# A change to a kernel

A Trainium2 kernel in raw Bass. Each change is traced through the code before it is run; then its result is given, and at the end why.

## The inputs

From the reference program:

~~~python
kernel_name = 'mk_adaln_d1_jaxref_r8_f4a0f6'
~~~

The reference program's inputs, by name, type and shape:

~~~text
L0_attn_x: float32 [2, 1024, 256]
L0_attn_Wq: float32 [256, 2048]
L0_attn_bq: float32 [2048]
L0_attn_Wk: float32 [256, 2048]
L0_attn_bk: float32 [2048]
L0_attn_Wv: float32 [256, 2048]
L0_attn_bv: float32 [2048]
L0_attn_Wo: float32 [2048, 256]
L0_attn_bo: float32 [256]
L0_ffn_wq_gate: int32 [704, 256]
L0_ffn_s_gate: float32 [704]
L0_ffn_wq_up: int32 [704, 256]
L0_ffn_s_up: float32 [704]
L0_ffn_wq_down: int32 [256, 704]
L0_ffn_s_down: float32 [256]
L0_c: float32 [2, 256]
L0_wmod: float32 [256, 1536]
~~~

## The kernel

This version passes the check below. Parts that the changes do not touch are left out, as marked.

~~~python
from contextlib import ExitStack
import numpy as np
import concourse.bass as bass
from concourse import mybir
F32 = mybir.dt.float32
F32R = mybir.dt.float32r
BF16 = mybir.dt.bfloat16
I32 = mybir.dt.int32
ALU = mybir.AluOpType
ACT = mybir.ActivationFunctionType
AX = mybir.AxisListType.X
P = 128
BATCH, SEQ, DIM = 2, 1024, 256
HEADS, DH = 16, 128
# ... lines 15 to 17 left out
KT = DIM // P
NQ = SEQ // P
NTT = TOK // P
CH = 512
NCH = TOK // CH
HM = (HID + P - 1) // P
HLAST = HID - (HM - 1) * P
FULL = HM - 1
PAIRS = HEADS // 2
UNITS = 2 * BATCH
# ... lines 28 to 30 left out
SCALE = DH ** -0.5
# ... lines 32 to 34 left out
COL_BQ, COL_BK, COL_BV = 0, HEADS, 2 * HEADS
COL_C = 3 * HEADS
COL_SG = COL_C + BATCH * KT
COL_SU = COL_SG + HM
COL_SD = COL_SU + HM
NCOLS = COL_SD + KT
SROWS = NCOLS - COL_SG
MOD_SA, MOD_CA, MOD_SB, MOD_CB, MOD_GA, MOD_GB = (KT * j for j in range(6))
LATE_PAIRS = [(which, p) for p in range(HM // 2) for which in range(2)]
DOWN_PAIRS = HM // 2
GU = 8
# ... lines 46 to 63 left out
T_GROUPS = [0 if s in SIDE_STEPS else (t + 4) // 4 for s, t in enumerate(ORDER)]
T_UNIT = sum(T_GROUPS)
def first_group(u, step):
    here = T_GROUPS if u != ALL_UNITS - 1 else [(t + 4) // 4 for t in ORDER]
    return sum(here[:step])
# ... lines 69 to 107 stand in the diff
        make:W10- turn:3.1 turn:4.0 make:W11- scores:6 make:D1 turn:5.0 scores:7 make:D2 turn:5.1""",
    SCALAR_PLAN: """out:K0+ exp:7- turn:6.0- exp:0 out:Q0+ turn:7.0- turn:7.1- high:P0- turn:0.0 exp:1 exp:2
        high:P1- turn:1.0 turn:1.1 exp:3 turn:2.0 exp:4 gated:0 out:D0 turn:3.0
        exp:5 turn:3.1 turn:4.0 out:D1 exp:6 turn:5.0 out:D2 turn:5.1""",
    VECTOR_PLAN: """largest:3 max:0 turn:6.0- turn:7.0- turn:7.1- max:1 low:P0- max:2 turn:0.0 moments:0
        low:P1- max:3 sum:W00- turn:1.0 width:X max:4 turn:1.1 turn:2.0 sum:W01- max:5 turn:3.0 sum:W10- turn:3.1 turn:4.0
        sum:W11- max:6 max:7 turn:5.0 turn:5.1"""}
ENDING = {
    TENSOR_PLAN: """turn:6.0- turn:7.0- turn:7.1- make:P0- make:P1- xn2:0 xn2:1 make:W00- make:W01- make:W10- make:W11-
        xn2:2 xn2:3 ffn:0 ffn:1 ffn:2 ffn:3 ffn:4 ffn:5""",
    SCALAR_PLAN: """exp:7- turn:6.0- turn:7.0- turn:7.1- silu_table:0 high:P0- normal:0 normal:1 normal:2 normal:3
        normal:4 normal:5 normal:6 normal:7 high:P1- h2out:0 h2out:1 h2out:2 silu:0 h2out:3 silu:1 gu:0 silu:2 gu:1 silu:3 gu:2
# ... lines 120 to 128 stand in the diff
    plan = last.get(u, {}).get(plan, plan)
    for token in plan.split():
        what, name = token.rstrip("+-").split(":")
        v = u + {"+": 1, "-": -1}.get(token[-1], 0)
        if what == "split":
            which = "QKVO".index(name)
            n = v // UNITS + (which != WO)
            if v % UNITS == (0 if which == WO else 2) and n < PAIRS and v < ALL_UNITS:
                out.append((what, which, n))
        elif name[0] in "LDXB":
            kind = {"L": "late", "D": "down", "X": "width", "B": "bias"}[name[0]]
            out.append((what, v, (kind, int(name[1:] or 0))))
        elif what in ("float", "largest", "moments", "newton", "normal", "ffn", "silu", "gu", "xn", "xout", "xlow",
                      "gates", "bias", "gated", "xn2", "h2out", "silu_table", "mods"):
            out.append((what, v, (int(name),)))
        elif name[0] in "KQ":
# ... lines 145 to 148 left out
        elif what in ("side", "back"):
# ... lines 150 to 165 left out
FIRST_QK = [("qk", 0, 1, 0), ("qk", 0, 0, 0), ("qk", 0, 1, 1), ("qk", 0, 0, 1)]
FIRST_V = [("v", 0, 0), ("v", 0, 1)]
BEFORE_LOOP = FIRST_QK + FIRST_V + [piece for what, _, piece in unit_plan(TENSOR_PLAN, 0) if what == "make"]
PIECES = FIRST_QK + FIRST_V + [piece for u in range(ALL_UNITS + 1) for what, _, piece in unit_plan(TENSOR_PLAN, u)
                               if what == "make"]
PIECE_AT = {piece: n for n, piece in enumerate(PIECES)}
RANK = {piece: sum(other[0] == piece[0] for other in PIECES[:n]) for piece, n in PIECE_AT.items()}
PER_PASS = {"qk": 4 * UNITS, "v": 2 * UNITS, "pv": 2 * UNITS, "wo": 4 * UNITS, "gate": 0, "bias": 0, "late": 0, "down": 0, "width": 0}
PIECES_PER_PASS = sum(PER_PASS.values())
class Span:
# ... lines 176 to 180 left out
    def count(self, n, per_round):
        return n if self.i is None else self.i * per_round + (n - per_round)
    def pieces(self, piece):
        return self.count(PIECE_AT[piece] + 1, PIECES_PER_PASS)
    def rank(self, piece, more=0):
        return self.count(RANK[piece] + more, PER_PASS[piece[0]])
    def bank(self, piece):
        return PIECE_AT[piece] % 2
    def before(self, piece):
        n = PIECE_AT[piece]
        return PIECES[n - 2] if n >= 2 else None
    def tiles(self, u, step):
        return self.count(u * NQ + step, TILES)
    def passes(self, n):
# ... lines 195 to 200 stand in the diff
        return self.count((u + 1) * each, UNITS * each)
def unit_batch(u):
    return u // 2 % BATCH
def build(nc, x, wq, bq, wk, bk, wv, bv, wo, bo, wq_gate, s_gate, wq_up, s_up, wq_down, s_down, c, wmod,
          cos, sin, out):
    with ExitStack() as ctx:
        def sem(name):
            return ctx.enter_context(nc.semaphore(name))
        base = (nc.sbuf_base + 31) // 32 * 32
        KB = 1024
        A_HTH, A_HTL, A_Y = 0, 16 * KB, 32 * KB
        A_QK, A_V, A_PT = 48 * KB, 80 * KB, 112 * KB
        A_W, A_ROPE, A_RAW, A_P, A_SMALL = 148 * KB, 172 * KB, 188 * KB, 194 * KB, 194 * KB + 512 * P_BLOCKS
# ... lines 214 to 216 left out
        def at(name, offset, shape, dt):
            return nc.alloc_sbuf_tensor_at(name, shape, dt, offset=base + offset)
# ... lines 219 to 221 left out
            small_at[0] += (size + 31) // 32 * 32
            return t
        hT_hi = at("hT_hi", A_HTH, [P, KT, TOK], F32R)
        hT_lo = at("hT_lo", A_HTL, [P, KT, TOK], F32R)
# ... lines 226 to 231 stand in the diff
        pT_lo = at("pT_lo", A_PT + 18 * KB, [P, NQ + 1, CH], F32R)
        w_hi = at("w_hi", A_W, [P, 3, KT, 2 * DH], F32R)
        w_lo = at("w_lo", A_W + 6 * KB, [P, 3, KT, 2 * DH], F32R)
        wo_hi = at("wo_hi", A_WO, [P, 2, DIM], F32R)
        wo_lo = at("wo_lo", A_WO + 2 * KB, [P, 2, DIM], F32R)
        o_hi = at("o_hi", A_O, [P, 2, CH], F32R)
        o_lo = at("o_lo", A_O + 4 * KB, [P, 2, CH], F32R)
        cos_sb = at("cos_sb", A_ROPE, [P, SEQ], F32)
        sin_sb = at("sin_sb", A_ROPE + 4 * KB, [P, SEQ], F32)
        straight = at("straight", A_ROPE + 8 * KB, [P, 2, CH], F32)
        swapped = at("swapped", A_ROPE + 12 * KB, [P, 2, CH], F32)
# ... lines 243 to 250 left out
        cols = small("cols", [P, NCOLS], F32)
        bq_s = small("bq_s", [P, HEADS], F32)
# ... lines 253 to 310 left out
        largest = small("largest", [P, 7], F32)
# ... lines 312 to 318 left out
        ps_r = ctx.enter_context(nc.psum_tensor("ps_r", [P, 2, CH], F32))
# ... lines 320 to 330 left out
        raw_ready = [sem(f"raw_{x}_ready") for x in ("wq", "wk", "wv", "wo")]
# ... lines 332 to 337 left out
        mod_ready = sem("mod_ready")
# ... lines 339 to 349 left out
        w_hi_ready = [sem(f"{x}_hi_ready") for x in ("wq", "wk", "wv", "wo")]
        w_ready = [sem(f"{x}_ready") for x in ("wq", "wk", "wv", "wo")]
        scores_ready = sem("scores_ready")
        max_ready = sem("max_ready")
        exp_ready = sem("exp_ready")
# ... lines 355 to 360 stand in the diff
        side_hi_ready = {t: sem(f"side_hi_ready{t}") for t in SIDE}
        side_ready = {t: sem(f"side_ready{t}") for t in SIDE}
        piece_made = sem("piece_made")
        y_added = sem("y_added")
        straight_ready = sem("straight_ready")
        swapped_ready = [sem(f"swapped_ready{n}") for n in range(2)]
        first_swapped = [sem(f"first_swapped{n}") for n in range(4)]
        rotated = sem("rotated")
        qk_sum = sem("qk_sum")
        qk_hi_ready = sem("qk_hi_ready")
        qk_ready = sem("qk_ready")
# ... lines 372 to 416 left out
        w_buffers = [(w_raw[:, j, :, :], w_hi[:, j, :, :], w_lo[:, j, :, :]) for j in range(3)]
# ... lines 418 to 428 left out
        def rope_buffers(piece):
            return (straight_b, swapped_b) if piece in FIRST_QK[2:] else (straight, swapped)
# ... lines 431 to 454 left out
        def _(sp):
            def load_w(j, n):
# ... lines 457 to 460 left out
                sp.dma_start(w_buffers[j][0], src).then_inc(raw_ready[j], 16)
            def load_x(n):
                sp.dma_start(x_in[:, 4 * n:4 * n + 4, :], x_t[:, 4 * n:4 * n + 4, :]).then_inc(x_ready[n], 16)
            def load_mod(j, part, done):
                sp.dma_start(wmod_a[:, :, j, :], wmod_t[:, :, part, :]).then_inc(done, 16)
            sp.dma_start(c_rows[:, :], c.rearrange("b (k p) -> (b k) p", p=P)).then_inc(c_ready, 16)
# ... lines 467 to 477 left out
            sp.dma_start(cos_sb[:, :], cos).then_inc(tables_ready, 16)
            sp.dma_start(sin_sb[:, :], sin).then_inc(tables_ready, 16)
# ... lines 480 to 482 left out
            for j, part in enumerate((2, 5)):
                sp.dma_start(wmod_g[:, :, j, :], wmod_t[:, :, part, :]).then_inc(wmod_b_ready, 16)
            sp.wait_ge(zeroed, 1)
            for src, r0 in ((s_gate, 0), (s_up, HM)):
                sp.dma_start(s_rows[r0:r0 + HM - 1, :], src[0:(HM - 1) * P].rearrange("(m p) -> m p", p=P))\
                    .then_inc(s_rows_ready, 16)
                sp.dma_start(s_rows[r0 + HM - 1:r0 + HM, 0:HLAST],
                             src[(HM - 1) * P:HID].rearrange("(a p) -> a p", a=1)).then_inc(s_rows_ready, 16)
            sp.dma_start(s_rows[2 * HM:SROWS, :], s_down.rearrange("(k p) -> k p", p=P)).then_inc(s_rows_ready, 16)
            def swap_halves(ps, piece):
# ... lines 493 to 498 stand in the diff
                        .then_inc(first_swapped[RANK[piece]] if piece in FIRST_QK else swapped_ready[q], 16)
            def move_squares(ps, u, step):
                t = ORDER[step]
                sp.wait_ge(squares_ready, ps.sides(u, step, 1))
                sp.dma_start(side_out[SIDE.index(t)], squares[:, 0:(t + 1) * P]).then_inc(side_written[t], 16)
            def move_back(ps, u, step):
                t = ORDER[step]
                sp.wait_ge(side_written[t], ps.units_done(u, 16))
                dst = side_p[SIDE_SLOT[t]][:, 0:(t + 1) * P].rearrange("p (i f) -> p i f", i=P // SQUARE)
                src = side_out[SIDE.index(t)].rearrange("(i p) (j f) -> j p i f", p=SQUARE, j=P // SQUARE)
                for j in range(P // SQUARE):
                    sp.dma_start(dst[j * SQUARE:j * SQUARE + SQUARE, :, :], src[j]).then_inc(side_landed[t], 16)
            def run(ps):
                for u in ps.units:
# ... lines 513 to 520 left out
                    if n < PAIRS and u % UNITS == 1:
                        for j, shared in ((WK, WK), (WQ, WQ), (WV, WO)):
                            sp.wait_ge(w_ready[shared], ps.passes(n))
                            load_w(j, ps.passes(n))
                    if n < PAIRS and u % UNITS == 2:
                        sp.wait_ge(w_ready[WV], ps.passes(n + 1))
# ... lines 527 to 531 left out
            sp.dma_start(wo_all[:, :, :], wo_t).then_inc(wo_all_ready, 16)
            sp.wait_ge(w_ready[WV], 1)
# ... lines 534 to 537 left out
            sp.wait_ge(piece_made, PIECE_AT[("qk", ALL_UNITS - 3, 0, 1)] + 1)
            for n, src in enumerate((wq_gate, wq_up)):
                sp.dma_start(int_main[n][:, :, :], src[0:4 * P, :].rearrange("(m p) d -> p m d", p=P))\
                    .then_inc(ints_ready[n], 16)
                sp.dma_start(int_rest[:, n, 0, :], src[4 * P:5 * P, :]).then_inc(ints_ready[2], 16)
                sp.dma_start(int_rest[0:HLAST, n, 1, :], src[5 * P:HID, :]).then_inc(ints_ready[2], 16)
            run(Span(ALL_UNITS - 3, ALL_UNITS - 2))
            for j in range(4):
                sp.wait_ge(w_ready[j], PAIRS)
            down_src = wq_down.rearrange("(k p) h -> p k h", p=P)
            sp.dma_start(int_down[:, :, 0:HID], down_src).then_inc(ints_ready[3], 16)
            sp.dma_start(int_down[:, :, HID:HM * P], down_src[:, :, FULL * P:HID]).then_inc(ints_ready[3], 16)
            run(Span(ALL_UNITS - 2, ALL_UNITS - 1))
            def load_x2(n):
                sp.dma_start(x2[:, 4 * n:4 * n + 4, :], x_t[:, 4 * n:4 * n + 4, :]).then_inc(x2_in_ready[n], 16)
            sp.wait_ge(scores_ready, (ALL_UNITS - 1) * NQ)
            load_x2(0)
            load_x2(1)
            sp.wait_ge(scores_ready, ALL_UNITS * NQ)
            load_x2(2)
            load_x2(3)
            for first, size in OUT_TILES:
                sp.wait_ge(out_ready, first + size)
                sp.dma_start(out_t[:, first:first + size, :], y[:, first:first + size, :]).then_inc(stored, 16)
            sp.wait_ge(stored, 16 * len(OUT_TILES))
        @block.gpsimd
        def _(pool):
            pool.memset(s_rows[:, :], 0.0).then_inc(zeroed, 1)
            pool.memset(largest[:, :], 0.0).then_inc(largest_cleared, 1)
# ... lines 567 to 570 left out
                               pattern=[[-1, P]], channel_multiplier=1).then_inc(consts_ready, 1)
            pool.affine_select(out=mask_wide[:, SEQ - P:SEQ], in_=mask_wide[:, SEQ - P:SEQ], compare_op=ALU.is_ge,
                               fill=MASKED, base=0, pattern=[[-1, P]], channel_multiplier=1).then_inc(mask_ready, 1)
            def w_low(j, n):
                raw, hi, lo = w_buffers[j]
# ... lines 576 to 594 stand in the diff
                    pool.wait_ge(hT_ready, GROUPS4)
                pool.wait_ge(side_hi_ready[t], ps.units_done(u))
                pool.tensor_tensor(turned_at(t, 0, t + 1)(pT_lo).rearrange("p k (i c) -> p k i c", c=SQUARE), from_squares(side_p[SIDE_SLOT[t]], t)[:, t::-1, :, :],
# ... lines 598 to 604 stand in the diff
                buf = rope_buffers(piece)[1][:, n % 2, :]
                pool.wait_ge(first_swapped[n], 32)
                pool.tensor_tensor(buf, buf, sin_sb[:, piece[3] * CH:piece[3] * CH + CH], ALU.mult).then_inc(rotated, 1)
            def run(ps):
                for what, x, piece in ps.work(POOL_PLAN):
                    if what == "rotate":
                        rotate(ps, piece)
                    elif what == "low":
                        qk_low(ps, piece)
                    elif what == "side":
# ... lines 615 to 628 left out
            def add_rows(n, chain):
# ... lines 630 to 632 left out
                pool.tensor_tensor(x2[part], x2[part], y[part], ALU.add).then_inc(x2_ready, 1)
            def gate_wo():
                hi, lo = wo_hi[:, 1, :], wo_lo[:, 1, :]
                pool.wait_ge(piece_made, PIECE_AT[("wo", ALL_UNITS - 3, 1, 1)] + 1)
                pool.tensor_tensor(gated[:, :], hi.bitcast(F32), lo.bitcast(F32), ALU.add).then_inc(pool_chain, 1)
                pool.wait_ge(pool_chain, 5)
                pool.tensor_tensor(gated[:, :], gated[:, :], g_row[0][:, 1, :], ALU.mult).then_inc(gated_ready, 1)
            def gate_wo_low():
                pool.wait_ge(gated_hi_ready, 1)
                pool.tensor_tensor(wo_lo[:, 1, :], gated[:, :], wo_hi[:, 1, :].bitcast(F32), ALU.subtract).then_inc(wo_gated, 1)
# ... lines 643 to 658 left out
            def h2_low(n):
                pool.wait_ge(h2_hi_ready, n + 1)
                part = (slice(None), n % KT, slice(n // KT * CH, n // KT * CH + CH))
                pool.tensor_tensor(hT_lo[part], h2_at(n), hT_hi[part].bitcast(F32), ALU.subtract).then_inc(h2_ready, 1)
# ... lines 663 to 676 left out
            for n in range(NCH * HM - 2):
# ... lines 678 to 683 left out
                low = gu_lo[:, n % GU, :]
                if size == HLAST:
                    low = gu_hi[HLAST:P, n % GU, :]
                    pool.wait_ge(gu_split, n)
                pool.tensor_tensor(low, gu_at(n, size), gu_hi[0:size, n % GU, :].bitcast(F32), ALU.subtract)\
                    .then_inc(gu_split, 1)
                if size == HLAST:
                    pool.wait_ge(gu_split, n + 1)
        @block.scalar
# ... lines 693 to 710 stand in the diff
                                     ps_r[:, ps.bank(piece), :].rearrange("p (b n) -> p b n", b=BATCH), ACT.Copy)\
                    .then_inc(g_ready, 1)
            def qk_high(ps, piece):
# ... lines 714 to 720 stand in the diff
                nc.scalar.activation(v_hi[:, pb % BATCH, 2 * j:2 * j + 2, :],
                                     ps_r[:, ps.bank(piece), :].rearrange("p (t n) -> p t n", t=2),
                                     ACT.Copy).then_inc(v_hi_ready, 1)
            def o_high(ps, piece):
                act.wait_ge(piece_made, ps.pieces(piece))
                nc.scalar.activation(o_hi[:, piece[2], :], ps_r[:, ps.bank(piece), :], ACT.Copy).then_inc(o_hi_ready, 1)
            def col_out(first, size, n, src):
                act.wait_ge(cols_turned, n)
                nc.scalar.activation(cols[:, first:first + size], src[:, 0:size], ACT.Copy).then_inc(cols_ready, 1)
            def mod_out(n, src):
                first, last = ((MOD_SA, MOD_SB), (MOD_SB, MOD_GB + KT))[n]
                nc.scalar.activation(mod[:, first:last, :], src[:, 0:(last - first) * BATCH].rearrange("p (j b) -> p j b", b=BATCH),
                                     ACT.Copy).then_inc(mod_ready, 1)
# ... lines 734 to 745 left out
            def h_out(n):
# ... lines 747 to 752 left out
                nc.scalar.activation(hT_hi[:, k, n // KT * CH:n // KT * CH + CH], src, ACT.Identity, bias=shift,
                                     scale=gain).then_inc(hhi_ready, 1)
            col_out(COL_C, BATCH * KT, 1, ps_s[:, 0, COLS_BANK[0]:SEQ])
            act.wait_ge(cols_ready, 1)
            nc.scalar.activation(tanh_c[:, :], cols[:, COL_C:COL_SG], ACT.Tanh, scale=0.5).then_inc(tanh_ready, 1)
# ... lines 758 to 833 left out
            def down_out(ps, piece):
                n, bank = piece[1], ps.bank(piece)
# ... lines 836 to 838 left out
            def normal(t):
                act.wait_ge(rstd2_ready, t // 8 + 1)
                nc.scalar.activation(xn2[t // 4][:, t % 4, :], x2[:, t, :], ACT.Identity, bias=shift_x2[:, t:t + 1],
                                     scale=rstd[:, t:t + 1]).then_inc(xn2_ready, 1)
            def h2_parts(n, src):
# ... lines 844 to 846 left out
                nc.scalar.activation(hT_hi[:, k, n // KT * CH:n // KT * CH + CH], src, ACT.Identity, bias=shift,
                                     scale=gain).then_inc(h2_hi_ready, 1)
# ... lines 849 to 853 left out
            def gate_silu(n):
# ... lines 855 to 859 left out
                nc.scalar.activation(silu_g[0:size, n % 2, :], ps_s[0:size, n % 2, 0:CH], ACT.Silu,
                                     scale=cols[0:size, COL_SG + m:COL_SG + m + 1])\
# ... lines 862 to 926 left out
        def _(dve):
# ... lines 928 to 943 left out
            def spreads(last, tiles):
# ... lines 945 to 949 left out
                nc.vector.tensor_scalar(var[:, part], mv[:, part, 1], EPS, None, ALU.add).then_inc(var_ready, 1)
# ... lines 951 to 967 left out
            nc.vector.tensor_scalar(silu_c[:, :], silu_c[:, :], 0.5, None, ALU.mult).then_inc(silu_ready, 1)
            norm(x_in, lambda t: xn[:, t, :], range(NTT // 2), lambda n: dve.wait_ge(x_ready[n], 16), xn_ready)
            def gains(n):
                part = (slice(None), slice((MOD_CA, MOD_CB)[n], (MOD_CA, MOD_CB)[n] + KT), slice(None))
                dve.wait_ge(mod_ready, n + 1)
                nc.vector.tensor_scalar(mod[part], mod[part], 1.0, None, ALU.add).then_inc(gain_ready, 1)
            gains(0)
            dve.wait_ge(cols_ready, 2)
            nc.vector.tensor_scalar(bq_s[:, :], cols[:, COL_BQ:COL_BQ + HEADS], SCALE, None, ALU.mult).then_inc(bq_ready, 1)
            def h_low(n):
                dve.wait_ge(hhi_ready, n + 1)
# ... lines 979 to 984 stand in the diff
                    dve.wait_ge(x_ready[2 + n // 2], 16)
                    for t in range(NTT // 2 + 2 * n, NTT // 2 + 2 * n + 4):
                        last = nc.vector.bn_stats(bn[:, t, :], x_in[:, t, :])
                h_low(n)
            spreads(last, range(NTT // 2, NTT))
            reciprocal_roots(range(NTT // 2, NTT))
            nc.vector.scalar_tensor_tensor(shift_x2[:, late], mv[:, late, 0], -1.0, rstd[:, late], ALU.mult, ALU.mult)\
                .then_inc(shift_ready, 1)
            def qk_add(ps, piece):
                q = RANK[piece] % 2
# ... lines 995 to 1000 stand in the diff
                part = (slice(None), pb % BATCH, slice(2 * j, 2 * j + 2), slice(None))
                nc.vector.tensor_tensor(v_lo[part], ps_r[:, ps.bank(piece), :].rearrange("p (t n) -> p t n", t=2),
                                        v_hi[part].bitcast(F32), ALU.subtract).then_inc(v_ready, 1)
            def o_low(ps, piece):
                chunk = piece[2]
                dve.wait_ge(o_hi_ready, ps.rank(piece, 1))
                nc.vector.tensor_tensor(o_lo[:, chunk, :], ps_r[:, ps.bank(piece), :], o_hi[:, chunk, :].bitcast(F32),
                                        ALU.subtract).then_inc(o_ready, 1)
            def cosine(n):
                buf = rope_buffers(FIRST_QK[n])[0][:, n % 2, :]
                dve.wait_ge(first_swapped[n], 32)
                link(nc.vector.tensor_tensor(buf, buf, cos_sb[:, FIRST_QK[n][3] * CH:FIRST_QK[n][3] * CH + CH], ALU.mult))
            def first_low(n):
                _, unit, which, chunk = FIRST_QK[n]
                dve.wait_ge(qk_hi_ready, n + 1)
                hi, lo = qk_at(unit % 2, which, chunk * CH, CH)
                nc.vector.tensor_tensor(lo, rope_buffers(FIRST_QK[n])[0][:, n % 2, :], hi.bitcast(F32), ALU.subtract)\
                    .then_inc(qk_ready, 1)
# ... lines 1019 to 1037 left out
            def bias_row(ps, piece):
                dve.wait_ge(piece_made, ps.pieces(piece))
# ... lines 1040 to 1046 left out
            def gate_columns():
                gains(1)
                dve.wait_ge(cols_ready, 3)
                gates, scaled = mod[:, MOD_GA:MOD_GB + KT, :], mod[:, MOD_GB:MOD_GB + KT, :]
# ... lines 1051 to 1054 left out
                nc.vector.tensor_tensor(scaled, scaled, cols[:, COL_SD:COL_SD + KT, None].broadcast_to([P, KT, BATCH]),
                                        ALU.mult).then_inc(gates_ready, 1)
            def turn_low(ps, u, step, j):
# ... lines 1058 to 1062 left out
                nc.vector.tensor_tensor(
                    turned_at(t, k0, k1)(pT_lo),
                    ps_t[:, (first_group(u, step) + j) % 2, 0:(k1 - k0) * P].rearrange("p (k q) -> p k q", q=P),
                    turned_at(t, k0, k1)(pT_hi).bitcast(F32), ALU.subtract).then_inc(pT_ready, 1)
# ... lines 1067 to 1079 left out
            def wo_add(ps, piece):
                _, u, chunk, j = piece
# ... lines 1082 to 1088 left out
                total = y
                if u == ALL_UNITS - 1:
                    dve.wait_ge(x2_ready, 3 + chunk)
                    total = x2
# ... lines 1093 to 1133 left out
            def weights_max(which):
# ... lines 1135 to 1143 left out
                else:
                    link(nc.vector.tensor_reduce(largest[:, 6:7], f_down[:, :, :].rearrange("p k h -> p (k h)"), AX, ALU.max,
                                                 apply_absolute_value=True))
                    nc.vector.tensor_reduce(largest_of[:, :], largest[:, :], AX, ALU.max).then_inc(largest_ready, 1)
            def weights_width(ps, piece):
                dve.wait_ge(piece_made, ps.pieces(piece))
# ... lines 1150 to 1164 left out
            def do(ps, what, x, piece):
# ... lines 1166 to 1177 left out
                elif what == "width":
                    weights_width(ps, piece)
                elif what == "ffn":
                    gate_times_up(*piece)
                elif what == "xlow":
# ... lines 1183 to 1190 stand in the diff
            run(Span(0, 1))
            with dve.Fori(0, LAST) as i:
                run(Span(1, 1 + UNITS, i))
            run(Span(1 + LAST * UNITS, ALL_UNITS + 1))
            def finish(first, size, src):
                part = (slice(None), slice(first, first + size), slice(None))
                link(nc.vector.tensor_tensor(src, src, g_row[1][:, first // NQ, None, :].broadcast_to([P, size, DIM]), ALU.mult))
                ins = nc.vector.tensor_tensor(y[part], src, x2[part], ALU.add)
# ... lines 1199 to 1210 left out
            nc.vector.tensor_tensor(gu_lo[:, (last - 1) % GU, :], gu_at(last - 1, P),
                                    gu_hi[:, (last - 1) % GU, :].bitcast(F32), ALU.subtract).then_inc(gu_split, 1)
            dve.wait_ge(gu_hi_ready, last + 1)
            dve.wait_ge(gu_split, last)
            nc.vector.tensor_tensor(gu_hi[HLAST:P, last % GU, :], gu_at(last, HLAST),
                                    gu_hi[0:HLAST, last % GU, :].bitcast(F32), ALU.subtract).then_inc(gu_split, 1)
# ... lines 1217 to 1220 left out
        def _(pe):
# ... lines 1222 to 1229 left out
                if mlo is None:
                    return nc.tensor.matmul(out, slo, mhi, start=False, stop=last)
                return nc.tensor.matmul(out, shi, mlo, start=False, stop=last)
            def wait_bank(ps, piece):
                old = ps.before(piece)
                if old is None:
# ... lines 1236 to 1241 stand in the diff
                    pe.wait_ge(o_ready, ps.rank(old, 1))
                elif old[0] == "gate":
                    pe.wait_ge(g_ready, ps.rank(old, 1))
                elif old[0] == "late":
                    pe.wait_ge(late_full, old[1] + 1)
                elif old[0] == "down":
                    pe.wait_ge(down_full, old[1] + 1)
                elif old[0] == "width":
                    pe.wait_ge(wide_ready, 1)
                elif old[0] == "bias":
                    pe.wait_ge(attn_bias_ready, old[1] + 1)
                else:
                    pe.wait_ge(y_added, ps.rank(old, 2))
# ... lines 1255 to 1258 left out
            def make(ps, piece):
                wait_bank(ps, piece)
                dst = ps_r[:, ps.bank(piece), :]
                if piece[0] == "qk":
                    _, u, which, chunk = piece
                    if u % UNITS == 0 and chunk == 0:
                        pe.wait_ge(w_ready[which], ps.passes(u // UNITS + 1))
# ... lines 1266 to 1268 left out
                elif piece[0] == "v":
                    _, pb, j = piece
                    if pb == 1:
                        pe.wait_ge(hT_ready, GROUPS4 // 2 + KT * (j // 2 + 1))
                    if pb % BATCH == 0 and j == 0:
                        pe.wait_ge(w_ready[WV], ps.passes(pb // BATCH + 1))
# ... lines 1275 to 1279 left out
                elif piece[0] == "pv":
                    _, u, chunk = piece
                    b, d0 = unit_batch(u), u % 2 * DH
                    if u % 2 == 0 and chunk == 0:
                        pe.wait_ge(v_ready, ps.rank(("v", u // 2, 3), 1))
# ... lines 1285 to 1304 left out
                elif piece[0] == "down":
                    pe.wait_ge(wf_ready[3], 1)
                    for m in (2 * piece[1], 2 * piece[1] + 1):
                        for k in range(KT):
                            at_ = m % 2 * DIM + k * P
# ... lines 1310 to 1326 left out
                else:
                    _, u, chunk, j = piece
# ... lines 1329 to 1340 left out
            def scores(ps, u, step):
# ... lines 1342 to 1354 left out
            def turn(ps, u, step, j):
# ... lines 1356 to 1359 left out
                bank = (first_group(u, step) + j) % 2
# ... lines 1361 to 1364 left out
                for k in range(k0, k1):
                    at_ = (k if t < 4 else k0 + k1 - 1 - k) - k0
# ... lines 1367 to 1372 left out
            def modulation(n, dst):
                for j in ((0, 1), (2, 3, 4, 5))[n]:
                    for k in range(KT):
                        for kk in range(KT):
                            at_ = (KT * (j - 2 * n) + k) * BATCH
# ... lines 1378 to 1461 left out
            def down_part(out, t, chunk, m, wide_weights):
                slot, at_ = (chunk * HM + m) % GU, t * P
                hi, lo = gu_hi[:, slot, at_:at_ + P], gu_lo[:, slot, at_:at_ + P]
# ... lines 1465 to 1495 left out
            def gate_up_part(dst, chunk, k, weights, wide_weights):
                hi, lo = h_at(k, chunk * CH, CH)
# ... lines 1498 to 1533 left out
def rotary_tables():
    inv_freq = np.float32(1.0) / (10000.0 ** (np.arange(0, DH, 2) / DH)).astype(np.float32)
    freqs = np.arange(SEQ, dtype=np.float32)[None, :] * inv_freq[:, None]
    cos = np.cos(freqs.astype(np.float64)).astype(np.float32)
# ... lines 1538 to 1542 left out
def kernel(**inputs):
# ... lines 1544 to 1547 left out
    cos, sin = rotary_tables()
# ... lines 1549 to 1556 left out
~~~

## The check

Each version is built for the chip and then run in the instruction-level simulator with its race detector on. The run must end, and the outputs must be finite and agree with the reference within bounds. A version can fail by a data race, a semaphore race, a deadlock, NaN or inf, wrong values, a read of memory that it has not written, or a refusal by the build. The simulator fills memory that was never written with NaN and refuses most reads of bytes that still belong to an earlier tile.

## Change 1, to the kernel above

~~~diff
--- before.py
+++ after.py
@@ -69,39 +69,37 @@
 T_TOTAL = (ALL_UNITS - 1) * T_UNIT + first_group(ALL_UNITS - 1, NQ)
 WQ, WK, WV, WO = range(4)
 TENSOR_PLAN = """make:K0+ make:Q0+ scores:0 turn:6.0- turn:7.0- scores:1 scores:2 turn:7.1- make:P0- turn:0.0
-        make:P1- scores:3 make:W00- make:K1+ scores:4 make:W01- turn:2.0 make:Q1+
-        make:W10- scores:5 make:W11- make:V0 turn:4.0 scores:6 make:V1 turn:5.0 scores:7
-        turn:5.1"""
-SCALAR_PLAN = """out:K0+ exp:7- turn:6.0- exp:0 split:V out:Q0+ turn:7.0- turn:7.1- high:P0- turn:0.0 exp:1 exp:2
-        high:P1- high:K0+ high:Q0+ exp:3 out:K1+ split:K turn:2.0 exp:4 out:Q1+
-        split:Q side:1 exp:5 turn:4.0 high:V0 high:K1+ high:V1 turn:5.0 exp:6 split:O side:3 turn:5.1 high:Q1+"""
-VECTOR_PLAN = """max:0 turn:6.0- turn:7.0- turn:7.1- max:1 low:P0- add:K0+ max:2 side:1 turn:0.0 add:Q0+ low:P1- max:3
-        sum:W00- max:4 sum:W01- turn:2.0 sum:W10- side:3 max:5 sum:W11- add:K1+
-        turn:4.0 max:6 low:V0 add:Q1+ low:V1 max:7 turn:5.0 turn:5.1"""
-POOL_PLAN = """rotate:K0+ split:V rotate:Q0+ low:K0+ low:Q0+ rotate:K1+ split:K rotate:Q1+ split:Q low:K1+ side:1 low:Q1+
+        make:K1+ scores:3 make:Q1+ scores:4 make:P1- make:W00- turn:2.0 scores:5 make:W01- make:W10- turn:4.0 make:V0
+        scores:6 make:W11- make:V1 turn:5.0 scores:7 turn:5.1"""
+SCALAR_PLAN = """out:K0+ exp:7- out:Q0+ turn:6.0- exp:0 turn:7.0- turn:7.1- split:V exp:1 exp:2 high:P0- turn:0.0
+        high:K0+ out:K1+ high:Q0+ out:Q1+ exp:3 split:K exp:4 split:Q high:K1+ high:P1- turn:2.0 high:Q1+
+        side:1 exp:5 turn:4.0 high:V0 side:3 exp:6 split:O high:V1 turn:5.0 turn:5.1"""
+VECTOR_PLAN = """cos:K0+ cos:Q0+ max:0 turn:6.0- max:1 turn:7.0- max:2 turn:7.1- low:P0- side:1 turn:0.0 cos:K1+ max:3
+        cos:Q1+ max:4 side:3 low:P1- sum:W00- turn:2.0 max:5 split:Q sum:W01- sum:W10- turn:4.0 low:V0 max:6 sum:W11- low:V1
+        max:7 turn:5.0 turn:5.1"""
+POOL_PLAN = """rotate:K0+ rotate:Q0+ low:K0+ low:Q0+ split:V rotate:K1+ rotate:Q1+ split:K low:K1+ low:Q1+ side:1
         side:3 split:O"""
-SYNC_PLAN = """swap:K0+ swap:Q0+ side:1 back:1 swap:K1+ swap:Q1+ side:3 back:3"""
+SYNC_PLAN = """swap:K0+ swap:Q0+ side:1 swap:K1+ swap:Q1+ back:1 side:3 back:3"""
 PLANS_0 = {
     TENSOR_PLAN: """make:P0- make:P1- mods:1 scores:0 xn:4 make:K0+ xn:5 scores:1 make:Q0+ xn:6 xn:7 scores:2 scores:3
         make:B0 turn:0.0 make:B1 scores:4 make:K1+ turn:2.0 scores:5 make:Q1+ make:V0
         turn:4.0 scores:6 make:V1 turn:5.0 scores:7 turn:5.1""",
     SCALAR_PLAN: """exp:0 out:K0+ xout:4 xout:5 exp:1 out:Q0+ xout:6 xout:7 exp:2 turn:0.0 exp:3 high:K0+ high:Q0+
         side:1 exp:4 out:K1+ turn:2.0 out:Q1+ exp:5 turn:4.0 high:V0 high:V1 high:K1+ turn:5.0 exp:6 split:O side:3 turn:5.1 high:Q1+""",
-    VECTOR_PLAN: """max:0 max:1 xlow:4 xlow:5 max:2 side:1 max:3 add:K0+ xlow:6 xlow:7 turn:0.0 sum:B0 add:Q0+ sum:B1
-        max:4 gates:0 turn:2.0 side:3 max:5
-        turn:4.0 max:6 low:V0 add:K1+ low:V1 max:7 turn:5.0 add:Q1+ turn:5.1""",
-    POOL_PLAN: """rotate:K0+ rotate:Q0+ low:K0+ low:Q0+ rotate:K1+ rotate:Q1+ low:K1+ side:1 low:Q1+ side:3 bias:0 split:O"""}
+    VECTOR_PLAN: """max:0 cos:K0+ max:1 xlow:4 cos:Q0+ xlow:5 max:2 side:1 max:3 xlow:6 xlow:7 turn:0.0 sum:B0 sum:B1
+        max:4 gates:0 cos:K1+ turn:2.0 side:3 max:5 cos:Q1+
+        turn:4.0 max:6 low:V0 low:V1 max:7 turn:5.0 turn:5.1""",
+    POOL_PLAN: """rotate:K0+ rotate:Q0+ low:K0+ low:Q0+ rotate:K1+ rotate:Q1+ low:K1+ low:Q1+ side:1 side:3 bias:0 split:O"""}
 PLANS_30 = {
     TENSOR_PLAN: """make:K0+ make:Q0+ scores:0 turn:6.0- turn:7.0- scores:1 scores:2 turn:7.1- make:P0- turn:0.0
-        make:P1- scores:3 make:W00- make:K1+ scores:4 make:W01- turn:2.0 make:Q1+
-        make:W10- scores:5 make:W11- make:L0 make:L1 turn:4.0 scores:6 make:L2 make:L3 turn:5.0 scores:7
-        make:L4 turn:5.1 make:L5""",
-    SCALAR_PLAN: """out:K0+ exp:7- turn:6.0- exp:0 out:Q0+ turn:7.0- turn:7.1- float:3 high:P0- turn:0.0 exp:1 exp:2
-        high:P1- high:K0+ high:Q0+ exp:3 out:K1+ turn:2.0 exp:4 out:Q1+
-        side:1 exp:5 out:L0 turn:4.0 out:L1 high:K1+ out:L2 turn:5.0 out:L3 exp:6 side:3 turn:5.1 out:L4 high:Q1+ out:L5""",
-    VECTOR_PLAN: """largest:0 max:0 turn:6.0- turn:7.0- turn:7.1- max:1 low:P0- add:K0+ max:2 side:1 turn:0.0 add:Q0+ largest:1
-        low:P1- max:3 sum:W00- max:4 sum:W01- turn:2.0 sum:W10- side:3 max:5 sum:W11- add:K1+
-        turn:4.0 max:6 largest:2 add:Q1+ max:7 turn:5.0 turn:5.1"""}
+        make:K1+ scores:3 make:Q1+ scores:4 make:P1- make:W00- turn:2.0 scores:5 make:W01- make:W10- turn:4.0 make:L0 make:W11-
+        make:L1 scores:6 make:L2 make:L3 turn:5.0 scores:7 make:L4 turn:5.1 make:L5""",
+    SCALAR_PLAN: """out:K0+ exp:7- out:Q0+ turn:6.0- exp:0 turn:7.0- turn:7.1- float:3 exp:1 exp:2 high:P0- turn:0.0
+        high:K0+ out:K1+ high:Q0+ out:Q1+ exp:3 exp:4 high:K1+ high:P1- turn:2.0 high:Q1+
+        side:1 exp:5 turn:4.0 out:L0 out:L1 out:L2 turn:5.0 out:L3 exp:6 side:3 turn:5.1 out:L4 out:L5""",
+    VECTOR_PLAN: """cos:K0+ cos:Q0+ largest:0 max:0 turn:6.0- max:1 turn:7.0- max:2 turn:7.1- low:P0- side:1 turn:0.0 cos:K1+ max:3
+        cos:Q1+ max:4 side:3 low:P1- sum:W00- turn:2.0 max:5 sum:W01- sum:W10- largest:1 turn:4.0 max:6 sum:W11- largest:2 max:7
+        turn:5.0 turn:5.1"""}
 PLANS_31 = {
     TENSOR_PLAN: """make:K0+ make:Q0+ scores:0 turn:6.0- turn:7.0- scores:1 scores:2 turn:7.1- make:P0- turn:0.0
         make:P1- scores:3 turn:1.0 make:W00- make:X scores:4 turn:1.1 turn:2.0 make:W01- scores:5 make:D0 turn:3.0
@@ -120,9 +118,9 @@
         silu:4 gu:3 silu:5 gu:4""",
     VECTOR_PLAN: """turn:6.0- turn:7.0- turn:7.1- moments:1 newton:0 low:P0- low:P1- sum:W00- sum:W01-
         sum:W10- sum:W11- moments:2 ffn:0 ffn:1 moments:3 ffn:2 newton:2 ffn:3 ffn:4 ffn:5"""}
-UNIT_29 = {SCALAR_PLAN: """out:K0+ exp:7- turn:6.0- exp:0 out:Q0+ turn:7.0- turn:7.1- high:P0- turn:0.0 exp:1 float:0 exp:2
-        high:P1- high:K0+ high:Q0+ exp:3 float:1 out:K1+ turn:2.0 exp:4 out:Q1+ float:2
-        side:1 exp:5 turn:4.0 high:V0 high:K1+ high:V1 turn:5.0 exp:6 side:3 turn:5.1 high:Q1+"""}
+UNIT_29 = {SCALAR_PLAN: """out:K0+ exp:7- out:Q0+ turn:6.0- exp:0 turn:7.0- turn:7.1- exp:1 exp:2 high:P0- turn:0.0
+        high:K0+ out:K1+ high:Q0+ out:Q1+ exp:3 float:0 exp:4 high:K1+ high:P1- turn:2.0 float:1 high:Q1+
+        side:1 exp:5 turn:4.0 high:V0 float:2 side:3 exp:6 high:V1 turn:5.0 turn:5.1"""}
 def unit_plan(plan, u):
     out = []
     last = {0: PLANS_0, ALL_UNITS - 3: UNIT_29, ALL_UNITS - 2: PLANS_30, ALL_UNITS - 1: PLANS_31, ALL_UNITS: ENDING}
@@ -195,6 +193,10 @@
         return self.count(n, 1)
     def groups(self, u, step, more=0):
         return self.count(u * T_UNIT + first_group(u, step) + more, UNITS * T_UNIT)
+    def swaps(self, piece, earlier=0):
+        return self.count((RANK[piece] - 4 - earlier) // 2 * 32 + 32, PER_PASS["qk"] // 2 * 32)
+    def cosines(self, piece):
+        return self.count(RANK[piece] - 3, PER_PASS["qk"])
     def sides(self, u, step, more=0):
         return self.count(u * N_SIDE + sum(s < step for s in SIDE_STEPS) + more, UNITS * N_SIDE)
     def units_done(self, u, each=1):
@@ -226,6 +228,7 @@
         y = at("y", A_Y, [P, NTT, DIM], F32)
         qk_hi = at("qk_hi", A_QK, [P, 2, 2, SEQ], F32R)
         qk_lo = at("qk_lo", A_QK + 16 * KB, [P, 2, 2, SEQ], F32R)
+        qk_cos = at("qk_cos", A_QK + 16 * KB, [P, 2, 2, SEQ], F32)
         v_hi = at("v_hi", A_V, [P, BATCH, NQ, 2 * DH], F32R)
         v_lo = at("v_lo", A_V + 16 * KB, [P, BATCH, NQ, 2 * DH], F32R)
         pT_hi = at("pT_hi", A_PT, [P, NQ + 1, CH], F32R)
@@ -355,6 +358,7 @@
         turned = sem("turned")
         pT_hi_ready = sem("pT_hi_ready")
         pT_ready = sem("pT_ready")
+        cos_ready = sem("cos_ready")
         squares_ready = sem("squares_ready")
         side_written = {t: sem(f"side_written{t}") for t in SIDE}
         side_landed = {t: sem(f"side_landed{t}") for t in SIDE}
@@ -493,6 +497,9 @@
                 q = RANK[piece] % 2
                 src, dst = rope_buffers(piece)
                 sp.wait_ge(straight_ready, ps.rank(piece, 1))
+                if RANK[piece] >= 6:
+                    sp.nop(nofuse=True)
+                    sp.wait_ge(qk_ready, ps.rank(piece, -1))
                 half = DH // 2
                 for a, b in ((0, half), (half, 0)):
                     sp.dma_start(dst[a:a + half, q, :], src[b:b + half, q, :])\
@@ -576,19 +583,19 @@
                 pool.wait_ge(w_hi_ready[j], n + 1)
                 pool.tensor_tensor(lo, raw, hi.bitcast(F32), ALU.subtract).then_inc(w_ready[j], 1)
             def rotate(ps, piece):
-                q, chunk = RANK[piece] % 2, piece[3]
-                pool.wait_ge(swapped_ready[q], ps.count((RANK[piece] - 4) // 2 * 32 + 32, PER_PASS["qk"] // 2 * 32))
-                cs = slice(chunk * CH, chunk * CH + CH)
-                pool.tensor_tensor(swapped[:, q, :], swapped[:, q, :], sin_sb[:, cs], ALU.mult)
-                pool.tensor_tensor(straight[:, q, :], straight[:, q, :], cos_sb[:, cs], ALU.mult).then_inc(rotated, 1)
+                _, unit, which, chunk = piece
+                q = RANK[piece] % 2
+                pool.wait_ge(swapped_ready[q], ps.swaps(piece))
+                at_ = slice(chunk * CH, chunk * CH + CH)
+                pool.tensor_tensor(swapped[:, q, :], swapped[:, q, :], sin_sb[:, at_], ALU.mult).then_inc(rotated, 1)
+                pool.wait_ge(cos_ready, ps.cosines(piece))
+                pool.wait_ge(rotated, ps.rank(piece, 1))
+                pool.tensor_tensor(swapped[:, q, :], swapped[:, q, :], qk_cos[:, unit % 2, which, at_], ALU.add).then_inc(qk_sum, 1)
             def qk_low(ps, piece):
                 _, unit, which, chunk = piece
-                if piece == ("qk", 1, 1, 0):
-                    pool.wait_ge(mod_ready, 2)
                 pool.wait_ge(qk_hi_ready, ps.rank(piece, 1))
                 hi, lo = qk_at(unit % 2, which, chunk * CH, CH)
-                pool.tensor_tensor(lo, rope_buffers(piece)[0][:, RANK[piece] % 2, :], hi.bitcast(F32), ALU.subtract)\
-                    .then_inc(qk_ready, 1)
+                pool.tensor_tensor(lo, swapped[:, RANK[piece] % 2, :], hi.bitcast(F32), ALU.subtract).then_inc(qk_ready, 1)
             def side_low(ps, u, step):
                 t = ORDER[step]
                 if u == 0:
@@ -598,7 +605,6 @@
                                    turned_at(t, 0, t + 1)(pT_hi).bitcast(F32).rearrange("p k (i c) -> p k i c", c=SQUARE),
                                    ALU.subtract).then_inc(side_ready[t], 1)
             w_low(WK, 0)
-            w_low(WQ, 0)
             w_low(WV, 0)
             pool.wait_ge(tables_ready, 32)
             for n, piece in enumerate(FIRST_QK):
@@ -693,18 +699,20 @@
         def _(act):
             def w_high(j):
                 raw, hi, _ = w_buffers[j]
-                nc.scalar.activation(hi, raw, ACT.Copy).then_inc(w_hi_ready[j], 1)
+                nc.scalar.activation(hi, raw, ACT.Copy, scale=SCALE if j == WQ else 1.0).then_inc(w_hi_ready[j], 1)
             def qk_out(ps, piece):
                 _, unit, which, _ = piece
                 q = RANK[piece] % 2
                 act.wait_ge(piece_made, ps.pieces(piece))
-                if RANK[piece] >= 4:
+                if RANK[piece] >= 6:
+                    act.wait_ge(swapped_ready[q], ps.swaps(piece, 2))
+                elif RANK[piece] >= 4:
                     act.wait_ge(qk_ready, ps.rank(piece, -1))
                 act.nop(nofuse=True)
                 head = ps.count(unit // UNITS * 2 + unit % 2, 2)
                 bias = (bq_s if which == 0 else cols[:, COL_BK:COL_BK + HEADS])[:, bass.ds(head, 1)]
-                nc.scalar.activation(rope_buffers(piece)[0][:, q, :], ps_r[:, ps.bank(piece), :], ACT.Identity, bias=bias,
-                                     scale=SCALE if which == 0 else 1.0).then_inc(straight_ready, 1)
+                nc.scalar.activation(rope_buffers(piece)[0][:, q, :], ps_r[:, ps.bank(piece), :], ACT.Identity, bias=bias)\
+                    .then_inc(straight_ready, 1)
             def gate_out(ps, piece):
                 act.wait_ge(piece_made, ps.pieces(piece))
                 nc.scalar.activation(g_row[piece[1]][:, :, :],
@@ -714,7 +722,8 @@
                 _, unit, which, chunk = piece
                 act.wait_ge(qk_sum, ps.rank(piece, 1))
                 hi, _ = qk_at(unit % 2, which, chunk * CH, CH)
-                nc.scalar.activation(hi, rope_buffers(piece)[0][:, RANK[piece] % 2, :], ACT.Copy).then_inc(qk_hi_ready, 1)
+                total = rope_buffers(piece)[0] if piece in FIRST_QK else swapped
+                nc.scalar.activation(hi, total[:, RANK[piece] % 2, :], ACT.Copy).then_inc(qk_hi_ready, 1)
             def v_high(ps, piece):
                 _, pb, j = piece
                 act.wait_ge(piece_made, ps.pieces(piece))
@@ -979,6 +988,11 @@
                 part = (slice(None), n % KT, slice(n // KT * CH, n // KT * CH + CH))
                 nc.vector.tensor_tensor(hT_lo[part], h32[:, n % 4, :], hT_hi[part].bitcast(F32), ALU.subtract)\
                     .then_inc(hT_ready, 1)
+            def wq_low(n):
+                raw, hi, lo = w_buffers[WQ]
+                dve.wait_ge(w_hi_ready[WQ], n + 1)
+                nc.vector.scalar_tensor_tensor(lo, raw, SCALE, hi.bitcast(F32), ALU.mult, ALU.subtract).then_inc(w_ready[WQ], 1)
+            wq_low(0)
             late = slice(NTT // 2, NTT)
             for n in range(GROUPS4 // 2):
                 if n in (0, 2):
@@ -995,6 +1009,17 @@
                 here, there = rope_buffers(piece)
                 dve.wait_ge(rotated, ps.rank(piece, 1))
                 nc.vector.tensor_tensor(here[:, q, :], here[:, q, :], there[:, q, :], ALU.add).then_inc(qk_sum, 1)
+            def qk_cosine(ps, piece):
+                _, unit, which, chunk = piece
+                if unit == 1:
+                    dve.wait_ge(mod_ready, 2)
+                dve.wait_ge(piece_made, ps.pieces(piece))
+                dve.nop(nofuse=True)
+                head = ps.count(unit // UNITS * 2 + unit % 2, 2)
+                bias = (bq_s if which == 0 else cols[:, COL_BK:COL_BK + HEADS])[:, bass.ds(head, 1)]
+                at_ = slice(chunk * CH, chunk * CH + CH)
+                nc.vector.scalar_tensor_tensor(qk_cos[:, unit % 2, which, at_], ps_r[:, ps.bank(piece), :], bias, cos_sb[:, at_],
+                                               ALU.add, ALU.mult).then_inc(cos_ready, 1)
             def v_low(ps, piece):
                 _, pb, j = piece
                 dve.wait_ge(v_hi_ready, ps.rank(piece, 1))
@@ -1183,8 +1208,10 @@
                     h_low(*piece)
                 elif what == "gates":
                     gate_columns()
+                elif what == "split":
+                    wq_low(ps.passes(piece))
                 else:
-                    {"qk": qk_add, "v": v_low, "pv": o_low, "wo": wo_add, "bias": bias_row}[piece[0]](ps, piece)
+                    {"qk": qk_cosine, "v": v_low, "pv": o_low, "wo": wo_add, "bias": bias_row}[piece[0]](ps, piece)
             def run(ps):
                 for work in ps.work(VECTOR_PLAN):
                     do(ps, *work)
@@ -1236,6 +1263,8 @@
                     return
                 if old[0] == "qk":
                     pe.wait_ge(straight_ready, ps.rank(old, 1))
+                    if old not in FIRST_QK:
+                        pe.wait_ge(cos_ready, ps.cosines(old))
                 elif old[0] == "v":
                     pe.wait_ge(v_ready, ps.rank(old, 1))
                 elif old[0] == "pv":
~~~

### Trace

1. Hunks in order.
 - Plans (steady, 0, 29, 30): K1+/Q1+ move ahead of P1-, `add:` becomes `cos:`, split:Q moves from Pool to Vector, side:3 moves earlier, and sync issues swap K1/Q1 before back:1.
 - `swaps`, `cosines`: count helpers.
 - `qk_cos`: F32 name over `qk_lo`, at `A_QK + 16 * KB`.
 - `cos_ready`: new semaphore.
 - `swap_halves`: adds a wait on `qk_ready`.
 - `rotate`, `qk_low`: Pool adds into `swapped`; the mod_ready wait leaves Pool, and `w_low(WQ, 0)` goes.
 - `w_high`, `qk_out`, `qk_high`: SCALE moves to the weight; new guard on `straight`; hi is read from `swapped`.
 - `wq_low`, `qk_cosine`, dispatch: new Vector work.
 - `wait_bank`: also waits on `cos_ready`.

2. Ranks and buffers. FIRST_QK is ranks 0..3. Unit 0 makes ranks 4..7 (K0, Q0, K1, Q1) with q = 0,1,0,1. The loop's first trip makes 8..23.
 `swaps`: rank 4 gives 32, rank 6 gives 64, rank 8 gives 96. `swaps(piece, 2)` at rank 6 gives (6-4-2)//2*32+32 = 32, the end of rank 4's swap. Each q gets 8 swaps per pass, 8*32 = 256 = `PER_PASS["qk"] // 2 * 32`. The counts agree.

3. Is `straight[q]` overwritten too soon? Its only steady reader is the swap DMA pair. `act.wait_ge(swapped_ready[q], ps.swaps(piece, 2))` waits for all 32 increments of the previous pair. Ranks 4 and 5 keep the `qk_ready` wait, at 3 and 4, which covers ranks 0 and 1.

4. Is `swapped[q]` overwritten too soon? Rank r's DMA waits `qk_ready >= r-1`, so r-2's low has read it. At rank 6 this is 5: four from `first_low` plus rank 4's low. Could Pool's increment overtake `first_low(3)`? Rank 4's low follows its sum, which waits `cos_ready >= 1`, and that Vector instruction follows the four first lows. The mixed producers are ordered. The two DMAs share a semaphore, but only the full 32 is waited on, and the next pair on that q cannot start until the low has consumed the former.

5. Pool's arithmetic. The sine product increments `rotated`; Pool waits `rank+1` on it before the add, as needed for an in-place read. The add waits `cos_ready >= RANK-3`: 1,2,3,4 for ranks 4..7, matching Vector's cos order K0,Q0,K1,Q1. `qk_high` waits `qk_sum` and reads `swapped`; `qk_low` waits `qk_hi_ready`. The result is (ps+bias)*cos + swapped*sin, the former value.

6. The riskiest alias is `qk_cos` over `qk_lo`. Who writes first, and who may still read? Layout [P,2,2,SEQ] at 4 bytes equals `qk_lo`. Unit u writes slot (u+1)%2, last read by scores of u-1. Vector waits on piece_made of K0+, which TensorE issues after scores:7 of u-1; the Trainium skill's TensorE page states that matmuls complete in program order. Pool then reads the cosine in its sum, and only after qk_sum, then qk_hi_ready, does it write lo over it. Scores wait for the low values through `qk_ready`. Closed.
 For unit 1 the old Pool wait `mod_ready, 2` guarded this memory. It now stands in `qk_cosine` before the write, for K and Q both. The loop makes units 2 and up.

7. Could that earlier mod_ready wait block? Vector reaches it after max:0. TensorE does mods:1 before scores:0. The call of `mod_out(1)` is left out. If it came after exp:1 there would be a cycle, but nothing printed shows that.

8. PSUM reuse. The steady sequence is K0,Q0,P0,K1,Q1,P1,W00,W01,W10,V0,W11,V1: twelve pieces, alternating two banks. P0 reuses K0's bank, K1 reuses Q0's, P1 reuses K1's, W00 reuses Q1's. `wait_bank` asks for both `straight_ready` and `cos_ready` of the old piece, so neither reader is overwritten.

9. Two readers of one bank. `qk_out` on ScalarE and `qk_cosine` on VectorE both wait on piece_made and read `ps_r[:, bank, :]`. Nothing orders them. The Trainium skill's PSUM page says that on the chip ACT read against DVE read on one bank and quadrant raises PSUM_COLLISION. The bytes are only read, so this is no race over contents; whether the simulator reports two readers is not shown. This stays open as a risk.

10. Weights. `bq_s` is already bq*SCALE, and `w_high` scales only WQ, so Q = x*(SCALE*wq) + SCALE*bq. `wq_low` forms raw*SCALE - hi with three SBUF operands starting at partition 0. It waits `w_hi_ready[WQ]`, and the next raw load waits `w_ready[WQ]`, now incremented by Vector alone. The Q, K and V splits happen when v%4 == 2. Scalar's split:K and split:Q follow out:K1+ and out:Q1+, which wait for the last matmuls of the pass. Unit 30 has n = 8, not below PAIRS. `wq_low(0)` precedes the printed h_low loop; the first call of `w_high(WQ)` is left out.

11. Cycle search in a steady unit.
 - Scalar's out:K1+ needs swap K0; that needs the former K1 low, whose high was in the former unit.
 - High:K0+ needs Pool's sum, which needs cos:K0+, the first Vector item.
 - TensorE's Q1 needs low:P0-, before cos:K1+ on Vector; it holds.
 - Exp:4 now precedes Scalar's turn:2.0. If it needs step 2's block free, TensorE reaches turn:2.0 after P1 and W00, which need K1/Q1 outputs, their cosines and o_low of P0, all independent of exp:4.
 - Vector's turn:2.0 low comes after sum:W00-, and W00 precedes the turn. Split:Q on Vector follows Scalar's by its own wait on `w_hi_ready[WQ]`, with no loop.
 - Pool's split:V now follows low:Q0+, which needs swap Q0. Sync's wait on `w_ready[WV]` stands after left-out lines of the same unit; the old plan already needed swap:K0+ before split:V, so that wait did not precede the swaps.
 No cycle appears.

12. Side tiles. `T_GROUPS` and turn:1.1/3.1 in the last plan put side steps in the second chunk. Scalar's side:1 follows high:P1-, so P1's reads of pT are over. Sync's back:1 follows swap:K1+, which waits on this unit's K0 low, later on Pool than the former side:3, so `side_p` is free.

13. Unit 30: bank order W10,L0,W11,L1,L2. L2 needs sum:W11-, which follows max:6, and scores:6 precedes L2. L3 needs L1, whose output Scalar takes before out:L2. It closes. Unit 29 shifts `float` items; their buffer placement is left out.

14. Operand legality: `scalar_tensor_tensor` reads one PSUM tensor, one SBUF tensor and a [P,1] SBUF scalar, so the rule of one PSUM tensor input holds. Pool touches only SBUF. No new space is taken.

15. Weighing: the new alias is closed by piece_made and then the chain cos_ready, qk_sum, qk_hi_ready; the buffers by `swaps` and `qk_ready`. The remaining dangers are the unordered double read of a PSUM bank, ahead of an unseen place for `mod_out(1)`. Neither is a shown fault of contents or order, so the forecast is a pass with the bank read as the main doubt.

Verdict before the run: it passes the check (chance of passing: 71 in 100).

### Result

The version failed with a data race.

~~~text
PsumBankConflict: PSUM bank conflict (core 0): DVE READ(ps_r) and the earlier Activation READ(ps_r) both use PSUM bank 6, partitions 0-31, and nothing orders them: the earlier instruction is Activation instruction #41 and engine DVE is only synchronized with Activation instructions through #37.
Prior Instruction I-1094 : ACT Activation out=[dt.float32@straight_67_set:[[1024, 128], [1, 512]]] in=[dt.float32@ps_r_set:[[1024, 128], [1, 512]], dt.float32@cols_77_set+17:[[66, 128], [1, 1]], 1, 0] func=ActivationFunctionType.Identity  update:S[straight_ready]++1
Current Instruction I-2358 : DVE TensorScalarPtr out=[dt.float32@qk_cos_54_set+3072:[[4096, 128], [1, 512]]] in=[dt.float32@ps_r_set:[[1024, 128], [1, 512]], dt.float32@cols_77_set+17:[[66, 128], [1, 1]], dt.float32@cos_sb_65_set:[[1024, 128], [1, 512]]] op0=AluOpType.add reverse0=False op1=AluOpType.mult reverse1=False apply_transpose=False is_tensor_scalar_addr=False is_scalar_tensor_tensor=True is_tensor_tensor_scan=False negate_second_output=False  update:S[cos_ready]++1
~~~

## Trying a fix

Step 9 names it: ACT I-1094 (#41, `qk_out`) and DVE I-2358 (`qk_cosine`, offset 3072, rank 4) read bank 6; DVE knows ACT only through #37. `straight_ready` orders them. Likely also: unit 0's Scalar `side:1` needs `back:1`, now behind `swap:K1+`, which needs the later `out:K1+`.

~~~diff
--- before.py
+++ after.py
@@ -86,5 +86,5 @@
         turn:4.0 scores:6 make:V1 turn:5.0 scores:7 turn:5.1""",
     SCALAR_PLAN: """exp:0 out:K0+ xout:4 xout:5 exp:1 out:Q0+ xout:6 xout:7 exp:2 turn:0.0 exp:3 high:K0+ high:Q0+
-        side:1 exp:4 out:K1+ turn:2.0 out:Q1+ exp:5 turn:4.0 high:V0 high:V1 high:K1+ turn:5.0 exp:6 split:O side:3 turn:5.1 high:Q1+""",
+        exp:4 out:K1+ turn:2.0 out:Q1+ side:1 exp:5 turn:4.0 high:V0 high:V1 high:K1+ turn:5.0 exp:6 split:O side:3 turn:5.1 high:Q1+""",
     VECTOR_PLAN: """max:0 cos:K0+ max:1 xlow:4 cos:Q0+ xlow:5 max:2 side:1 max:3 xlow:6 xlow:7 turn:0.0 sum:B0 sum:B1
         max:4 gates:0 cos:K1+ turn:2.0 side:3 max:5 cos:Q1+
@@ -1014,5 +1014,5 @@
                 if unit == 1:
                     dve.wait_ge(mod_ready, 2)
-                dve.wait_ge(piece_made, ps.pieces(piece))
+                dve.wait_ge(straight_ready, ps.rank(piece, 1))
                 dve.nop(nofuse=True)
                 head = ps.count(unit // UNITS * 2 + unit % 2, 2)
~~~

Rank 4 waits for `straight_ready` at 5, the increment of its own `qk_out`, which itself waited for `piece_made`; every later piece follows. Each `out` stands behind only those `exp` items whose `max` precedes the matching `cos`, so no cycle shows. Moving unit 0's `side:1` behind `out:Q1+` lets both swaps and then `back:1` run. Unseen waits of the side, `exp` and `mod_out` items remain the risk, since the first fault stopped the run early. Chance of passing: 70 in 100.

The patched version failed with a data race.

~~~text
PsumBankConflict: PSUM bank conflict (core 0): PE WRITE(ps_r) and the earlier DVE READ(ps_r) both use PSUM bank 6, partitions 0-31, and nothing orders them: the earlier instruction is DVE instruction #114 and engine PE is only synchronized with DVE instructions through #113. Two engines may not access one 2048-byte PSUM bank within the same 32-partition quadrant at the same time, reads included and whether or not their bytes overlap (here partitions 0-127 on DVE and 0-127 on PE): the bank is one single-ported RAM per partition and the hardware does not arbitrate. On trn2 the NEFF runs to completion and NRT reports TRAINIUM_NC_ERROR_TYPE_PSUM_COLLISION (NRT_EXEC_COMPLETED_WITH_ERR, code 1004), a colliding read can return corrupted data and a colliding Activation or DVE write is mostly dropped; measured for every pairing of a PE write, an Activation read or write and a DVE read or write in one block, clean across quadrants and across banks. Order the two with a semaphore wait, or put them on different banks. (neuron-cc's scheduler fences such pairs, in a pass concourse does not run; Ti
~~~

### A second try, on top of the first

The first fault is gone and one it hid shows. The message, cut at its end, gives PE's write of bank 6 as synchronized with DVE only through #113, not #114. Likely #114 is `low:V0` of unit 0. `wait_bank` takes `PIECES[n - 2]`, but the loop body is built once for units 1 to 4, with the pieces of one round later, and its first K0 finds unit 4's W11. Change 1 made a steady unit end in V0, W11, V1. On the first trip the piece two back is really unit 0's V0, yet PE waits only on `y_added` for W11, so DVE's `v_low` read is unguarded. V0 and K0 share one bank: numbers 14 and 16 + 48 are even. The steady order has to end in V0, V1, as unit 0 does. W11 and V0 change places on PE and DVE.

~~~diff
--- before.py
+++ after.py
@@ -70,11 +70,11 @@
 WQ, WK, WV, WO = range(4)
 TENSOR_PLAN = """make:K0+ make:Q0+ scores:0 turn:6.0- turn:7.0- scores:1 scores:2 turn:7.1- make:P0- turn:0.0
-        make:K1+ scores:3 make:Q1+ scores:4 make:P1- make:W00- turn:2.0 scores:5 make:W01- make:W10- turn:4.0 make:V0
-        scores:6 make:W11- make:V1 turn:5.0 scores:7 turn:5.1"""
+        make:K1+ scores:3 make:Q1+ scores:4 make:P1- make:W00- turn:2.0 scores:5 make:W01- make:W10- turn:4.0 make:W11-
+        scores:6 make:V0 make:V1 turn:5.0 scores:7 turn:5.1"""
 SCALAR_PLAN = """out:K0+ exp:7- out:Q0+ turn:6.0- exp:0 turn:7.0- turn:7.1- split:V exp:1 exp:2 high:P0- turn:0.0
         high:K0+ out:K1+ high:Q0+ out:Q1+ exp:3 split:K exp:4 split:Q high:K1+ high:P1- turn:2.0 high:Q1+
         side:1 exp:5 turn:4.0 high:V0 side:3 exp:6 split:O high:V1 turn:5.0 turn:5.1"""
 VECTOR_PLAN = """cos:K0+ cos:Q0+ max:0 turn:6.0- max:1 turn:7.0- max:2 turn:7.1- low:P0- side:1 turn:0.0 cos:K1+ max:3
-        cos:Q1+ max:4 side:3 low:P1- sum:W00- turn:2.0 max:5 split:Q sum:W01- sum:W10- turn:4.0 low:V0 max:6 sum:W11- low:V1
+        cos:Q1+ max:4 side:3 low:P1- sum:W00- turn:2.0 max:5 split:Q sum:W01- sum:W10- turn:4.0 sum:W11- max:6 low:V0 low:V1
         max:7 turn:5.0 turn:5.1"""
 POOL_PLAN = """rotate:K0+ rotate:Q0+ low:K0+ low:Q0+ split:V rotate:K1+ rotate:Q1+ split:K low:K1+ low:Q1+ side:1
~~~

Unit 1's K0 and Q0 then find V0 and V1 two back on every trip, and W11's bank is guarded inside the unit by V1's wait on `y_added`. Ranks within each kind and the twelve pieces per unit stay. ACT's `high:V0` now waits behind `scores:6`, whose operands and `exp:4` come earlier, so no cycle appears. Units 30 and 31 are unrolled. The identity of #114 is inferred, and left-out waits may hide another fault. Chance of passing: 70 in 100.

The patched version passed the check.

The pass confirms both cures together: VectorE's cosine waits for `qk_out`, and PE meets V0 and V1 two pieces back on each trip; it was not run on a chip. That #114 was `low:V0` was inferred, and moving unit 0's `side:1` rests on left-out lines; no run tested that hunk alone. Given up are the side-by-side bank reads and `make:V0` ahead of `scores:6`. `wait_bank` still depends on equal unit endings, so a check there would help.

## Why change 1 failed

Two rules decide the case. ScalarE and VectorE may not read one PSUM bank and quadrant unordered; the message says so, and the Trainium skill's PSUM page agrees that such reads raise `PSUM_COLLISION` and mostly return wrong data. A chip would be harmed whenever the reads overlap. Before the change only ScalarE read a qk piece from `ps_r`; the cosine product used `straight` in SBUF.

The second rule is that a loop body built once must name the right predecessor on each trip. `wait_bank` picks its semaphore from `PIECES[n - 2]`, and for the first pieces of the loop these stand in unit 4, at the end of a steady unit. The count grows with the trip, but the semaphore does not change. The old steady plan and unit 0 both ended in V0, V1, so `v_ready` was right for the first trip and for later ones. That equality protected the bank and is what the last patch restores.

The trace in hindsight. Step 9 found the exact pair, quoted the page's rule, then wrote "so this is no race over contents" and left it as a risk. The page says that read against read collides and mostly returns wrong data. With "Nothing orders them" already established, the printed code decided the case. Step 15 repeated the error.

Step 8 listed the steady sequence with its end V0, W11, V1, but compared banks only inside one unit. It did not carry the pieces over the loop's entry from unit 0, where the wait is the one built from a steady unit's end.

Step 11's "No cycle appears" examined only a steady unit. In unit 0, the failing `PLANS_0` has ScalarE do `side:1 exp:4 out:K1+`, while the new `SYNC_PLAN` puts `back:1` after `swap:K1+`. That swap waits `straight_ready` from `out:K1+`. ScalarE's `side:1` likely waits for the squares that `back:1` lands; its body is not printed. That likely deadlock was never seen in a run: the run of change 1 stopped first at the bank conflict, and both tries had `side:1` after `out:Q1+`.

To carry over. When a change gives a PSUM bank and quadrant a second reader on another engine, check that waits, direct or through other engines, order the two reads, since unordered ScalarE and VectorE reads there can collide. When a queue's shared plan is reordered, recheck each override plan, such as unit 0's, against it, and recheck the loop's entry and back edge wherever a wait is chosen from the previous item when the loop is built.
